# Gated cross-attention followed by an expert-choice mixture-of-experts feed-forward layer

A Trainium2 kernel in raw Bass, and a series of changes to it. Each change is traced through the code, then its result is given.

The kernel runs one instruction stream per engine in a `nc.Block()`, and explicit semaphores order all engines and DMAs. A prelude transposes the context, projects keys and values and prepares the first query chunk. Attention then runs over `NC` = 4 chunks with two head groups each, where the tensor engine interleaves scores, maxima and value products with short jobs in PSUM bank `JOB`, the scalar engine takes exponentials and copies, and the vector engine does maxima, splits, normalisation and layer norms. The sync engine stores the attention result and the normalised rows. After that each expert's 512 chosen rows are gathered by indirect DMA on GpSimd, passed through two matrix products and added into the output by an accumulating scatter.

## The inputs

The reference program's inputs, by name, type and shape:

~~~text
x: float32 [1, 2048, 256]
ctx_1024: float32 [1, 1601, 256]
g_xattn: float32 [1]
g_ffn: float32 [1]
L0_xattn_Wq: float32 [256, 32]
L0_xattn_bq: float32 [32]
L0_xattn_Wk: float32 [256, 32]
L0_xattn_bk: float32 [32]
L0_xattn_Wv: float32 [256, 32]
L0_xattn_bv: float32 [32]
L0_xattn_Wo: float32 [32, 256]
L0_xattn_bo: float32 [256]
L0_ffn_router_w: float32 [256, 8]
L0_ffn_router_b: float32 [8]
L0_ffn_w1: float32 [8, 256, 1024]
L0_ffn_b1: float32 [8, 1024]
L0_ffn_w2: float32 [8, 1024, 256]
L0_ffn_b2: float32 [8, 256]
~~~

## The kernel

This version passes the check below. Parts that the changes do not touch are left out, as marked.

~~~python
from contextlib import ExitStack
import numpy as np
import concourse.bass as bass
from concourse import mybir
F32 = mybir.dt.float32
F32R = mybir.dt.float32r
BF16 = mybir.dt.bfloat16
F16 = mybir.dt.float16
I32 = mybir.dt.int32
U32 = mybir.dt.uint32
ALU = mybir.AluOpType
ACT = mybir.ActivationFunctionType
AX = mybir.AxisListType
P = 128
S = 2048
D = 256
KEYS = 1601
NH = 8
HD = 4
E = 8
TOPK = 512
FF = 1024
EPS = 1e-5
SCALE = 1.0 / np.sqrt(np.float32(D / NH))
QT = S // P
NC = 4
CT = QT // NC
CW = CT * P
NKT = -(-KEYS // P)
FULLKT = KEYS // P
KREST = KEYS - FULLKT * P
HG = 4
NG = NH // HG
KB = [(0, 512), (512, 512), (1024, 512), (1536, KREST)]
NKB = len(KB) * NG
MAXW = 401
MAXSTEP = 400
HALVES = CT * HG * 2
KROW_M = 24
BITS = 30
BIG = 4096.0
KD = D // P
NF = FF // P
NT = TOPK // P
C_ID, C_SEL, C_LOW, C_GRP = 0, 128, 256, 384
C_MASK = 512
C_HEAD = 517
C_PT = 521
C_ONE = C_PT + 2 * QT
C_ALL = C_ONE + 128
C_IOTA = C_ALL
C_END = C_IOTA + TOPK
# ... lines 53 to 75 left out
def build(nc, x, ctxt, g_x, g_f, Wq, bq, Wk, bk, Wv, bv, Wo, bo, rw, rb, w1, b1, w2, b2, cf, cbits, out, x2d):
# ... lines 77 to 84 left out
    with es:
        def sb(name, shape, dt=F32):
            return es.enter_context(nc.sbuf_tensor(name, shape, dt))
        def sem(name):
            return es.enter_context(nc.semaphore(name))
# ... lines 90 to 109 left out
        def ar(name, shape, dt=F32):
            return arena.enter_context(nc.sbuf_tensor(name, shape, dt))
# ... lines 112 to 149 left out
        with nc.sbuf_tensor("ctx_sb", [P, NKT, D], F32) as ctx_sb, nc.sbuf_tensor("ctxT", [P, KD, KEYS], F32) as ctxT:
# ... lines 151 to 192 left out
        ps = es.enter_context(nc.psum_tensor("ps", [P, 8, 512], F32))
        PV, JOB = 6, 7
# ... lines 195 to 202 left out
        s_v, s_vp = sem("v_projected"), sem("v_ready")
        s_st1, s_mv1, s_ve1, s_rs1, s_xn = [sem(n) for n in ("ln1_stats", "ln1_mean_var", "ln1_var_eps", "ln1_rstd", "ln1_out")]
        s_st2, s_mv2, s_ve2, s_rs2, s_x2 = [sem(n) for n in ("ln2_stats", "ln2_mean_var", "ln2_var_eps", "ln2_rstd", "ln2_out")]
        s_xb = sem("x_plus_bo")
        s_T, s_Tt, s_Q = sem("xn_transposed"), sem("xn_taken"), sem("q_projected")
        s_xf, s_c1, s_t1, s_c2, s_rows, s_kpad = [sem(n) for n in ("qk_biased", "qk_high", "qk_rest", "qk_middle", "qk_rows", "k_padded")]
        s_mm, s_mr, s_nm, s_mhi, s_mp, s_mpl, s_qf = [sem(n) for n in ("max_scores", "max_reduced", "max_negated", "max_high", "max_parts", "max_placed", "q_full")]
        s_sc, s_ex, s_pv, s_o = sem("scores"), sem("probs_ready"), sem("pv_done"), sem("o_taken")
        s_S, s_rec, s_on = sem("rowsum_spread"), sem("rowsum_inverse"), sem("o_normalised")
        s_W, s_x1, s_X, s_Xt, s_R, s_lgT, s_L, s_lg = [sem(n) for n in ("wo_done", "x1_ready", "x2_transposed", "x2T_taken", "router_done", "logitsT", "logits_transposed", "logits")]
        s_out1, s_x2st = sem("x1_stored"), sem("x2_stored")
        s_b1p, s_b1t = sem("b1_transposed"), sem("b1_ready")
        s_dve = sem("vector_chain")
# ... lines 216 to 219 left out
        s_oh, s_sl, s_slt, s_idx, s_idxt = [sem(n) for n in ("onehots", "slots", "slots_taken", "indices", "indices_taken")]
        s_ip, s_ig = sem("put_indices"), sem("get_indices")
        s_gat, s_tr, s_th, s_tl = sem("rows_gathered"), sem("rows_transposed"), sem("rows_high"), sem("rows_low")
        s_w1in, s_w2in, s_w1h, s_w1l, s_w2h, s_w2l = [sem(n) for n in ("w1_in", "w2_in", "w1_high", "w1_low", "w2_high", "w2_low")]
        s_W1, s_hf, s_hh, s_hl = sem("up_done"), sem("h_ready"), sem("h_high"), sem("h_low")
        s_W2, s_bi, s_eo, s_put = sem("down_done"), sem("b2_added"), sem("expert_out"), sem("rows_added")
        block = es.enter_context(nc.Block())
        def kt_rows(kt):
            return P if kt < FULLKT else KREST
        def at_least(eng, s, n):
            if isinstance(n, int) and n <= 0:
                return
            eng.wait_ge(s, n)
        def apart(eng, s, n):
            at_least(eng, s, n)
            if not isinstance(n, int):
                eng.nop(nofuse=True)
        MS = NKT - 2
        def halves_of(kt):
            return range(HALVES * min(kt, MS) // MS, HALVES * min(kt + 1, MS) // MS)
        @block.sync
        def _(sp):
            sp.dma_start(cst[:, :], cf).then_inc(s_cst, 16)
            for j in range(3):
                sp.dma_start(ctx_sb[:, 4 * j:4 * j + 4, :], ctx_v[:, 4 * j:4 * j + 4, :]).then_inc(s_ctx[j], 16)
            sp.dma_start(ctx_sb[0:KREST, FULLKT, :], ctxt[0, FULLKT * P:KEYS, :]).then_inc(s_ctx[3], 16)
            for t, w in ((wk_sb, Wk), (wq_sb, Wq), (wv_sb, Wv)):
                sp.dma_start(t[:, :, :], w.rearrange("(k p) n -> p k n", p=P)).then_inc(s_wts, 16)
            for j, b in enumerate((bq, bk, bv)):
# ... lines 249 to 265 left out
            with sp.Fori(0, NC) as c:
                sp.wait_ge(s_x1, 2 * c + 2)
                sp.dma_start(out_v[:, bass.ts(c, CT), :], xs[:, bass.ts(c, CT), :]).then_inc(s_out1, 16)
                sp.wait_ge(s_x2, c + 1)
                sp.dma_start(x2_v[:, bass.ts(c, CT), :], x2[:, :, :]).then_inc(s_x2st, 16)
            with sp.Fori(1, E) as e:
                sp.wait_ge(s_w1h, e)
# ... lines 273 to 276 left out
                sp.dma_start(w2raw[:, :, :], w2_v[:, bass.ds(e, 1), :, :]).then_inc(s_w2in, 16)
            sp.wait_ge(s_out1, 16 * NC)
            sp.wait_ge(s_x2st, 16 * NC)
            sp.wait_ge(s_put, 16 * NT * E)
        @block.gpsimd
        def _(pool):
            nc.gpsimd.memset(wo_r[:, :, :], 0.0)
            nc.gpsimd.memset(mhalfp[:, :], -0.5)
            nc.gpsimd.memset(wqr[:, :, :, :], 0.0)
            nc.gpsimd.memset(wkr[:, :, :, :], 0.0)
            nc.gpsimd.memset(bqkr[:, :, :], 0.0).then_inc(s_zero, 1)
            nc.gpsimd.memset(mparts[:, :, :, :], 0.0).then_inc(s_zero, 1)
            nc.gpsimd.memset(vp[:, :, :, :, :], 0.0).then_inc(s_zero, 1)
            def rstd(c, mv, rs, s_mv, s_ve, s_rs, s_used):
                pool.wait_ge(s_mv, c + 1)
                apart(pool, s_used, c)
                nc.gpsimd.tensor_scalar(rs[:, :], mv[:, :, 1], EPS, None, ALU.add).then_inc(s_ve, 1)
                apart(pool, s_ve, c + 1)
                nc.gpsimd.tensor_tensor(rs[:, :], rs[:, :], mhalfp[:, :], ALU.pow).then_inc(s_rs, 1)
            def add_bo(c):
                apart(pool, s_xn, c + 1)
                nc.gpsimd.tensor_tensor(xs[:, bass.ts(c, CT), :], xs[:, bass.ts(c, CT), :],
                                        bob[:, :].unsqueeze(1).to_broadcast([P, CT, D]), ALU.add).then_inc(s_xb, 1)
            rstd(0, mv1, rstd1, s_mv1, s_ve1, s_rs1, s_xn)
            pool.wait_ge(s_bob, 1)
            add_bo(0)
            def chunk(i, last, first):
                if not last:
                    rstd(i + 1, mv1, rstd1, s_mv1, s_ve1, s_rs1, s_xn)
                    add_bo(i + 1)
                if not first:
                    rstd(i - 1, mv2, rstd2, s_mv2, s_ve2, s_rs2, s_x2)
            chunk(0, False, True)
            with pool.Fori(1, NC - 1) as i:
                chunk(i, False, False)
            chunk(NC - 1, True, False)
            rstd(NC - 1, mv2, rstd2, s_mv2, s_ve2, s_rs2, s_x2)
            def w1_low(e):
                pool.wait_ge(s_w1h, e + 1)
                nc.gpsimd.tensor_tensor(w1l[:, :, :], w1raw[:, :, :], w1h[:, :, :].bitcast(F32), ALU.subtract).then_inc(s_w1l, 1)
            def w2_low(e):
                pool.wait_ge(s_w2h, e + 1)
                nc.gpsimd.tensor_tensor(w2l[:, :, :], w2raw[:, :, :], w2h[:, :, :].bitcast(F32), ALU.subtract).then_inc(s_w2l, 1)
            def gather(e):
                pool.wait_ge(s_idx, e + 1)
                nc.gpsimd.tensor_copy(idx_get[:, :], idx_new[:, :]).then_inc(s_ig, 1)
                pool.wait_ge(s_ig, e + 1)
                for t in range(NT):
                    nc.gpsimd.indirect_dma_start(
                        out=toks[:, t, :], out_offset=None, in_=x2d,
                        in_offset=bass.IndirectOffsetOnAxis(ap=idx_get[:, t:t + 1], axis=0)).then_inc(s_gat, 16)
            def scatter(e):
                for t in range(NT):
                    apart(pool, s_eo, NT * e + t + 1)
                    nc.gpsimd.indirect_dma_start(
                        out=out_rows, out_offset=bass.IndirectOffsetOnAxis(ap=idx_put[:, t:t + 1], axis=0),
                        in_=eo[:, t, :], in_offset=None, compute_op=ALU.add).then_inc(s_put, 16)
            w1_low(0)
            pool.wait_ge(s_x2st, 16 * NC)
            gather(0)
            w2_low(0)
            pool.wait_ge(s_out1, 16 * NC)
            with pool.Fori(0, E - 1) as e:
                pool.wait_ge(s_idx, e + 2)
                pool.wait_ge(s_put, 16 * NT * e)
                apart(pool, s_gat, 16 * NT * (e + 1))
                nc.gpsimd.tensor_copy(idx_put[:, :], idx_get[:, :]).then_inc(s_ip, 1)
                apart(pool, s_ip, e + 1)
                nc.gpsimd.tensor_copy(idx_get[:, :], idx_new[:, :]).then_inc(s_ig, 1)
                pool.wait_ge(s_ig, e + 2)
                apart(pool, s_tr, KD * (e + 1))
                for t in range(NT):
                    nc.gpsimd.indirect_dma_start(
                        out=toks[:, t, :], out_offset=None, in_=x2d,
                        in_offset=bass.IndirectOffsetOnAxis(ap=idx_get[:, t:t + 1], axis=0)).then_inc(s_gat, 16)
                w1_low(e + 1)
                scatter(e)
                w2_low(e + 1)
            pool.wait_ge(s_put, 16 * NT * (E - 1))
            nc.gpsimd.tensor_copy(idx_put[:, :], idx_get[:, :]).then_inc(s_ip, 1)
            pool.wait_ge(s_ip, E)
            scatter(E - 1)
        @block.scalar
        def _(act):
            act.wait_ge(s_gate, 48)
            nc.scalar.activation(tg[:, :], gates[:, :], ACT.Tanh).then_inc(s_tg, 1)
            def take(dst, src, s):
                return nc.scalar.activation(dst, src, ACT.Copy).then_inc(s, 1)
            def qk_bias(n, g, w, col, bank, s_ready, cnt_ready):
                act.wait_ge(s_ready, cnt_ready)
                at_least(act, s_rows, n - 1)
                nc.scalar.activation(xf[:, g, 0:w], ps[:, bank, 0:w], ACT.Identity,
                                     bias=biasqk[:, col:col + 1]).then_inc(s_xf, 1)
            for j in range(4):
                for k in range(KD):
                    n = KD * j + k
                    act.wait_ge(s_ct, n + 1)
                    w = KB[j][1]
                    take(ctxT[:, k, 512 * j:512 * j + w], ps[:, n % 4, 0:w], s_ctt)
                if j == 0:
                    act.wait_ge(s_bias, 1)
                for g in range(NG):
                    n = NG * j + g
                    qk_bias(n, g, KB[j][1], NG + g, 4 + g, s_kp, n + 1)
            def take_T(c):
                for k in range(KD):
                    act.wait_ge(s_T, KD * c + k + 1)
                    if k == 0:
                        at_least(act, s_Q, NG * c)
                    take(xnT[:, k, :], job, s_Tt)
            take_T(0)
            for g in range(NG):
                qk_bias(NKB + g, g, CW, g, JOB, s_Q, g + 1)
            def exps(c, g, kt, i0):
                w = kt_rows(kt)
                step = NKT * (2 * c + g) + kt
                par = (NKT * g + kt) % 2
                for hh in range(HG):
                    act.wait_ge(s_sc, HG * step + hh + 1)
                    if hh == 0:
                        at_least(act, s_pv, step - 1)
                    nc.scalar.activation(probs[0:w, par, hh, :], ps[0:w, hh % 2, :], ACT.Exp,
                                         scale=float(SCALE)).then_inc(s_ex, 1)
            def take_o(u, g):
                act.wait_ge(s_pv, NKT * (u + 1))
                at_least(act, s_on, u - 1)
                take(osb[:, g, :], ps[:, PV, :], s_o)
            def take_X(c):
                for k in range(KD):
                    act.wait_ge(s_X, KD * c + k + 1)
                    if k == 0:
                        at_least(act, s_R, c)
                    take(x2T[:, k, :], job, s_Xt)
            def take_R(c):
                act.wait_ge(s_R, c + 1)
                at_least(act, s_L, c)
                nc.scalar.activation(lgT[:, :], ps[0:E, JOB, :], ACT.Identity, bias=rb_sb[:, :]).then_inc(s_lgT, 1)
            def chunk(i, first, last):
                for g in range(NG):
                    for kt in range(NKT):
                        exps(i, g, kt, i)
                        if kt == 0 and not (first and g == 0):
                            take_o(2 * i + g - 1, (g - 1) % 2)
                        if g == 0 and not last:
                            if kt == 2:
                                act.wait_ge(s_T, KD * (i + 1) + 1)
                                at_least(act, s_Q, NG * (i + 1))
                                take(xnT[:, 0, :], job, s_Tt)
                            if kt == 3:
                                act.wait_ge(s_T, KD * (i + 1) + 2)
                                take(xnT[:, 1, :], job, s_Tt)
                            if kt in (4, 5):
                                qk_bias(NKB + NG * (i + 1) + kt - 4, kt - 4, CW, kt - 4, JOB, s_Q,
                                        NG * (i + 1) + kt - 4 + 1)
                        if g == 1 and not first:
                            if kt in (3, 4):
                                act.wait_ge(s_X, KD * (i - 1) + kt - 3 + 1)
                                if kt == 3:
                                    at_least(act, s_R, i - 1)
                                take(x2T[:, kt - 3, :], job, s_Xt)
                            if kt == 6:
                                take_R(i - 1)
            chunk(0, True, False)
            with act.Fori(1, NC - 1) as i:
                chunk(i, False, False)
            chunk(NC - 1, False, True)
            take_o(2 * NC - 1, 1)
            def w1_high(e):
                act.wait_ge(s_w1in, 16 * (e + 1))
                take(w1h[:, :, :], w1raw[:, :, :], s_w1h)
            def w2_high(e):
                act.wait_ge(s_w2in, 16 * (e + 1))
                take(w2h[:, :, :], w2raw[:, :, :], s_w2h)
# ... lines 450 to 455 left out
            def rows_high(e):
                for k in range(KD):
                    act.wait_ge(s_tr, KD * e + k + 1)
                    take(tokh[:, k, :], ps[:, 1 + k, :], s_th)
            rows_high(0)
            def expert(e, more):
# ... lines 462 to 475 left out
                for t in range(NT):
# ... lines 477 to 480 left out
                    nc.scalar.activation(eo[:, t, :], biased[:, t % 2, :], ACT.Copy,
                                         scale=gall[:, bass.ds(e, 1), t]).then_inc(s_eo, 1)
            expert(0, True)
            with act.Fori(1, E - 1) as e:
                expert(e, True)
            expert(E - 1, False)
        @block.vector
        def _(dve):
            chain = [0]
            def link(ins):
                chain[0] += 1
                ins.then_inc(s_dve, 1)
                dve.wait_ge(s_dve, chain[0])
# ... lines 494 to 509 left out
                    last = nc.vector.tensor_copy(
                        bqkr[:, NG * j + g, :].rearrange("p (h j d) -> p h j d", h=HG, d=HD)[:, :, 0:6, :],
                        bias_sb[:, 32 * j + 16 * g:32 * j + 16 * g + 16].rearrange("p (h d) -> p h d", d=HD).unsqueeze(2).to_broadcast([1, HG, 6, HD]))
            last.then_inc(s_wrep, 1)
            dve.wait_ge(s_biasp, 1)
            nc.vector.tensor_copy(biasqk[:, 0:NG], job[:, 0:NG])
            nc.vector.tensor_scalar(biasqk[:, NG:2 * NG], job[:, NG:2 * NG], cst[:, C_MASK + 4:C_MASK + 5], None,
                                    ALU.add).then_inc(s_bias, 1)
            def ln_stats(c, src, st, mv, s_st, s_mv, s_used):
                for t in range(CT):
                    last = nc.vector.bn_stats(st[:, t, :], src(t))
                last.then_inc(s_st, 1)
                at_least(dve, s_used, c)
                apart(dve, s_st, c + 1)
                for t in range(CT):
                    last = nc.vector.bn_aggr(mv[:, t, :], st[:, t, :])
                last.then_inc(s_mv, 1)
            def ln_apply(c, src, dst, mv, rs, s_rs, s_done):
                dve.wait_ge(s_rs, c + 1)
                for t in range(CT):
                    last = nc.vector.tensor_scalar(dst[:, t, :], src(t), mv[:, t, 0:1], rs[:, t:t + 1], ALU.subtract, ALU.mult)
                last.then_inc(s_done, 1)
            def xs_tile(c):
                return lambda t: xs[:, bass.ds(CT * c + t, 1), :]
            def ln1_stats(c):
                apart(dve, s_rs1, c)
                ln_stats(c, xs_tile(c), stats1, mv1, s_st1, s_mv1, s_xn)
            def ln1_apply(c):
                at_least(dve, s_T, KD * c)
                ln_apply(c, xs_tile(c), xn, mv1, rstd1, s_rs1, s_xn)
            def ln2_stats(c):
                dve.wait_ge(s_x1, 2 * c + 2)
                apart(dve, s_rs2, c)
                ln_stats(c, xs_tile(c), stats2, mv2, s_st2, s_mv2, s_x2)
            def ln2_apply(c):
                at_least(dve, s_X, KD * c)
                if not (isinstance(c, int) and c == 0):
                    dve.wait_ge(s_x2st, 16 * c)
                ln_apply(c, xs_tile(c), x2, mv2, rstd2, s_rs2, s_x2)
            def split(n, half, w, mask, dst):
                dve.wait_ge(s_xf, n + 1)
                src = xf[:, half, 0:w]
                nc.vector.tensor_copy(c1[:, 0:w], src).then_inc(s_c1, 1)
                dve.wait_ge(s_c1, n + 1)
                nc.vector.scalar_tensor_tensor(t1[:, 0:w], c1[:, 0:w], cst[:, C_MASK + mask:C_MASK + mask + 1], src,
                                               ALU.mult, ALU.add).then_inc(s_t1, 1)
                dve.wait_ge(s_t1, n + 1)
                nc.vector.tensor_copy(c2[:, 0:w], t1[:, 0:w]).then_inc(s_c2, 1)
                dve.wait_ge(s_c2, n + 1)
                nc.vector.scalar_tensor_tensor(dst, c2[:, 0:w], cst[:, C_MASK + mask + 1:C_MASK + mask + 2], t1[:, 0:w],
                                               ALU.mult, ALU.add).then_inc(s_rows, 1)
# ... lines 561 to 577 left out
            def max_half(u, j):
                dve.wait_ge(s_mm, HALVES * u + j + 1)
                b = 2 + 2 * (j % 2)
                nc.vector.tensor_reduce(mhalf[:, j:j + 1], ps[:, b:b + 2, 0:MAXW], AX.XY, ALU.max).then_inc(s_mr, 1)
            def max_parts(u):
                dve.wait_ge(s_mr, HALVES * (u + 1))
                nc.vector.tensor_reduce(nmax[:, :], mhalf[:, :].rearrange("p (n h) -> p n h", h=2), AX.X, ALU.max,
                                        negate=True).then_inc(s_nm, 1)
                dve.wait_ge(s_nm, u + 1)
                at_least(dve, s_mpl, u)
                nm = nmax[:, :].rearrange("p (t h) -> p t h", h=HG)
                nc.vector.tensor_copy(mparts[:, :, :, KROW_M], nm).then_inc(s_mhi, 1)
                dve.wait_ge(s_mhi, u + 1)
                nc.vector.tensor_tensor(mparts[:, :, :, KROW_M + 1], nm, mparts[:, :, :, KROW_M], ALU.subtract).then_inc(s_mp, 1)
            def q_full(u, c, g):
                dve.wait_ge(s_mpl, u + 1)
                at_least(dve, s_sc, HG * NKT * (u - 1))
                nc.vector.tensor_tensor(qfull[:, g, :], job, qrows[:, g, bass.ts(c, CW)], ALU.add).then_inc(s_qf, 1)
            def normalise(u, c, g):
                dve.wait_ge(s_S, u + 1)
                nc.vector.reciprocal(rec[:, :], job).then_inc(s_rec, 1)
                dve.wait_ge(s_rec, u + 1)
                at_least(dve, s_W, 2 * c)
                nc.vector.tensor_tensor(onT[:, g, :], osb[:, g, :], rec[:, :], ALU.mult).then_inc(s_on, 1)
            def residual(c, j):
                dve.wait_ge(s_W, 2 * c + j + 1)
                dve.wait_ge(s_xb, c + 1)
                rows = xs[:, bass.ds(CT * c + 2 * j, 2), :]
                nc.vector.scalar_tensor_tensor(rows, job.rearrange("p (t d) -> p t d", t=2), tg[:, 0:1], rows,
                                               ALU.mult, ALU.add).then_inc(s_x1, 1)
            def take_L(c):
                dve.wait_ge(s_L, c + 1)
                nc.vector.tensor_copy(lg[:, bass.ts(c, CT), :], job[:, 0:CT * E].rearrange("p (t e) -> p t e", e=E)).then_inc(s_lg, 1)
            dve.wait_ge(s_zero, 2)
# ... lines 612 to 623 left out
            def chunk(i, first, last):
                for g in range(NG):
                    u = 2 * i + g
                    for kt in range(NKT):
                        if not (last and g == 1):
                            for j in halves_of(kt):
                                max_half(u + 1, j)
                        if kt == 1 and not (first and g == 0):
                            normalise(u - 1, (u - 1) // 2 if isinstance(i, int) else i - 1 + g, (g - 1) % 2)
                        if g == 0 and not last:
                            if kt == 0:
                                if first:
                                    for c in range(1, NC):
                                        dve.wait_ge(s_x[c], 16)
                                ln1_stats(i + 1)
                            if kt == 1:
                                ln1_apply(i + 1)
                            if kt in (4, 5):
                                split(NKB + NG * (i + 1) + kt - 4, kt - 4, CW, 0, qrows[:, kt - 4, bass.ts(i + 1, CW)])
                        if g == 0 and not first:
                            if kt in (7, 8):
                                residual(i - 1, kt - 7)
                            if kt == 9:
                                ln2_stats(i - 1)
                            if kt == 10:
                                ln2_apply(i - 1)
                        if g == 1 and not first and kt == 8:
                            take_L(i - 1)
                        if kt == MS - 1 and not (last and g == 1):
                            max_parts(u + 1)
                    if not (last and g == 1):
                        q_full(u + 1, i + g, (g + 1) % 2)
            chunk(0, True, False)
            with dve.Fori(1, NC - 1) as i:
                chunk(i, False, False)
            chunk(NC - 1, False, True)
            c = NC - 1
            normalise(2 * NC - 1, c, 1)
            residual(c, 0)
            residual(c, 1)
            ln2_stats(c)
            ln2_apply(c)
            dve.wait_ge(s_b1p, 1)
            nc.vector.tensor_copy(b1T[:, :], ps[:, 2, 0:E * NF]).then_inc(s_b1t, 1)
            take_L(c)
            dve.wait_ge(s_lg, NC)
            dve.wait_ge(s_out1, 16 * NC)
            dve.wait_ge(s_x2st, 16 * NC)
            link(nc.vector.tensor_reduce(rmax[:, :], lg[:, :, :], AX.X, ALU.max))
            nc.vector.tensor_tensor(rex[:, :, :], lg[:, :, :], rmax[:, :].unsqueeze(2).to_broadcast([P, QT, E]),
                                    ALU.subtract).then_inc(s_rd, 1)
            nc.vector.memset(thr[:, :], 0)
            nc.vector.memset(onesw[:, :], 1.0)
            nc.vector.tensor_copy(dat[:, :, :, 0:2], cst[:, C_PT:C_PT + 2 * QT].rearrange("p (t j) -> p t j", j=2)
                                  .unsqueeze(1).to_broadcast([P, E, QT, 2]))
            dve.wait_ge(s_re, 1)
            link(nc.vector.tensor_reduce(rsum[:, :], rex[:, :, :], AX.X, ALU.add))
            link(nc.vector.reciprocal(rsum[:, :], rsum[:, :]))
            nc.vector.tensor_tensor(score[:, :, :], rex[:, :, :].rearrange("p t e -> p e t"),
                                    rsum[:, :].unsqueeze(1).to_broadcast([P, E, QT]), ALU.mult).then_inc(s_score, 1)
# ... lines 684 to 724 left out
            def onehots(e, ts):
                for t in ts:
                    if t == 0:
                        at_least(dve, s_sl, e)
                    ins = nc.vector.tensor_scalar(onehot[:, t, :], iota_h[:, :], pos[:, bass.ds(QT * e + t, 1)], None, ALU.is_equal)
                    if t == QT - 1:
                        ins.then_inc(s_oh, 1)
            s_slot = s_dve
            ch = chain[0]
            def slots(e):
                dve.wait_ge(s_sl, e + 1)
                nc.vector.tensor_copy(slot[:, :, :], ps[:, 0, 0:5 * NT].rearrange("p (t j) -> p t j", j=5)).then_inc(s_slt, 1)
                dve.wait_ge(s_slt, e + 1)
                at_least(dve, s_ig, e)
                nc.vector.scalar_tensor_tensor(idx_new[:, :], slot[:, :, 0], float(QT), slot[:, :, 1], ALU.mult, ALU.add).then_inc(s_idx, 1)
                nc.vector.tensor_tensor(gsum[:, :], slot[:, :, 2], slot[:, :, 3], ALU.add).then_inc(s_dve, 1)
                dve.wait_ge(s_dve, ch + 2 * e + 1)
                nc.vector.tensor_tensor(gsum[:, :], gsum[:, :], slot[:, :, 4], ALU.add).then_inc(s_dve, 1)
                dve.wait_ge(s_dve, ch + 2 * e + 2)
                nc.vector.tensor_scalar(gall[:, bass.ds(e, 1), :], gsum[:, :].unsqueeze(1), tg[:, 1:2], None, ALU.mult)
            def rows_low(e):
                for k in range(KD):
                    dve.wait_ge(s_th, KD * e + k + 1)
                    nc.vector.tensor_tensor(tokl[:, k, :], ps[:, 1 + k, :], tokh[:, k, :].bitcast(F32), ALU.subtract).then_inc(s_tl, 1)
# ... lines 749 to 777 left out
        def _(pe):
            mm = nc.tensor.matmul
            pe.wait_ge(s_wrep, 1)
            for j in range(2 * NG):
                last = mm(job[:, j:j + 1], bqkr[:, j, :], cst[0:1, C_ONE:C_ONE + 1], start=True, stop=True)
            last.then_inc(s_biasp, 1)
            def k_project(j, g):
                lo, w = KB[j]
                n = NG * j + g
                pe.wait_ge(s_ctt, KD * (j + 1))
                at_least(pe, s_xf, n - 1)
                for k in range(KD):
                    last = mm(ps[:, 4 + g, 0:w], wkr[:, k, g, :], ctxT[:, k, lo:lo + w], start=(k == 0), stop=(k == KD - 1))
                last.then_inc(s_kp, 1)
            def transpose_xn(c, k):
                pe.wait_ge(s_xn, c + 1)
                for t in range(CT):
                    last = nc.tensor.transpose(job[:, P * t:P * t + P], xn[:, t, P * k:P * k + P], ident)
                last.then_inc(s_T, 1)
            def q_project(c, g):
                pe.wait_ge(s_Tt, KD * (c + 1))
                for k in range(KD):
                    last = mm(job, wqr[:, k, g, :], xnT[:, k, :], start=(k == 0), stop=(k == KD - 1))
                last.then_inc(s_Q, 1)
            for j in range(4):
                for k in range(KD):
                    n = KD * j + k
                    pe.wait_ge(s_ctx[j], 16)
                    at_least(pe, s_ctt, n - 3)
                    for t in range(4 if j < 3 else 1):
                        w = kt_rows(4 * j + t)
                        last = nc.tensor.transpose(ps[:, n % 4, P * t:P * t + w], ctx_sb[0:w, 4 * j + t, P * k:P * k + P],
                                                   cst[0:w, C_ID:C_ID + w])
                    last.then_inc(s_ct, 1)
                if j >= 1:
                    for g in range(NG):
                        k_project(j - 1, g)
            for g in range(NG):
                k_project(3, g)
            pe.wait_ge(s_bias, 1)
            for k in range(KD):
                at_least(pe, s_Tt, k)
                transpose_xn(0, k)
            for g in range(NG):
                at_least(pe, s_xf, NKB + g if g else 0)
                q_project(0, g)
            for kt in range(NKT):
                w = kt_rows(kt)
                o = ps[0:w, PV, 32 * kt:32 * kt + 32]
                for k in range(KD):
                    mm(o, ctxT[:, k, P * kt:P * kt + w], wv_sb[:, k, :], start=(k == 0), stop=False)
                last = mm(o, cst[0:1, C_ONE:C_ONE + w], bias_sb[0:1, 64:96], start=False, stop=True)
            last.then_inc(s_v, 1)
            def max_scores(u, c, g, j):
                t, hh, half = j // (2 * HG), (j // 2) % HG, j % 2
                if j == 0:
                    pe.wait_ge(s_rows, NKB + u + 1)
                at_least(pe, s_mr, HALVES * u + j - 1)
                q = qrows[:, g, bass.ds(CW * c + P * t, P)]
                for b in range(2):
                    lo = MAXSTEP * (2 * half + b)
                    last = mm(ps[:, 2 + 2 * (j % 2) + b, 0:MAXW], q, kpad[:, HG * g + hh, lo:lo + MAXW], start=True, stop=True)
                last.then_inc(s_mm, 1)
            def place_max(u):
                pe.wait_ge(s_mp, u + 1)
                for t in range(CT):
                    last = mm(job[:, P * t:P * t + P], mparts[:, t, :, :].rearrange("p h r -> p (h r)"), ident_bf[:, :], start=True, stop=True)
                last.then_inc(s_mpl, 1)
            def pv(step, c, g, kt):
                w = kt_rows(kt)
                par = (NKT * g + kt) % 2
                pe.wait_ge(s_ex, HG * (step + 1))
                if kt == 0:
                    at_least(pe, s_o, 2 * c + g)
                for hh in range(HG):
                    last = mm(ps[32 * hh:32 * hh + 32, PV, :], vp[0:w, kt, g, hh, :], probs[0:w, par, hh, :],
                              start=(kt == 0), stop=(kt == NKT - 1))
                last.then_inc(s_pv, 1)
            def spread_sums(u, g):
                pe.wait_ge(s_o, u + 1)
                mm(job, cst[:, C_SEL:C_SEL + P], osb[:, g, :], start=True, stop=True).then_inc(s_S, 1)
            def wo(c, j):
                if j == 0:
                    pe.wait_ge(s_on, 2 * c + 2)
                for t in range(2):
                    for g in range(NG):
                        a = P * (2 * j + t)
                        last = mm(job[:, D * t:D * t + D], onT[:, g, a:a + P], wo_r[:, g, :], start=(g == 0), stop=(g == NG - 1))
                last.then_inc(s_W, 1)
            def transpose_x2(c, k):
                pe.wait_ge(s_x2, c + 1)
                for t in range(CT):
                    last = nc.tensor.transpose(job[:, P * t:P * t + P], x2[:, t, P * k:P * k + P], ident)
                last.then_inc(s_X, 1)
            def router(c):
                pe.wait_ge(s_Xt, KD * (c + 1))
                for k in range(KD):
                    last = mm(job[0:E, :], rw_sb[:, k, :], x2T[:, k, :], start=(k == 0), stop=(k == KD - 1))
                last.then_inc(s_R, 1)
            def transpose_logits(c):
                apart(pe, s_lgT, c + 1)
                for t in range(CT):
                    last = nc.tensor.transpose(job[:, E * t:E * t + E], lgT[:, P * t:P * t + P], cst[0:E, C_ID:C_ID + E])
                last.then_inc(s_L, 1)
            pe.wait_ge(s_kpad, NKB)
            pe.wait_ge(s_bf, 1)
            pe.wait_ge(s_xf, NKB + NG)
            for j in range(HALVES):
                max_scores(0, 0, 0, j)
            pe.wait_ge(s_vp, 1)
            pe.wait_ge(s_rwts, 176)
            place_max(0)
            def chunk(i, first, last_):
                owner = [(s_qf, 2 * i + 1)]
                def short(fn, reader, *a):
                    at_least(pe, *owner[0])
                    fn(*a)
                    owner[0] = reader
                for g in range(NG):
                    u = 2 * i + g
                    pe.wait_ge(s_qf, u + 1)
                    for kt in range(NKT):
                        w = kt_rows(kt)
                        step = NKT * u + kt
                        halves = [] if last_ and g == 1 else list(halves_of(kt))
                        for hh in range(HG):
                            at_least(pe, s_ex, HG * step + hh - 1)
                            mm(ps[0:w, hh % 2, :], kpad[:, HG * g + hh, P * kt:P * kt + w], qfull[:, g, :],
                               start=True, stop=True).then_inc(s_sc, 1)
                            if hh == 1 and not (first and g == 0 and kt == 0):
                                if kt == 0:
                                    pv(step - 1, i + g - 1, (g - 1) % 2, NKT - 1)
                                else:
                                    pv(step - 1, i, g, kt - 1)
                            elif halves:
                                j = halves.pop(0)
                                max_scores(u + 1, i + g, (g + 1) % 2, j)
                        for j in halves:
                            max_scores(u + 1, i + g, (g + 1) % 2, j)
                        if kt == 1 and not (first and g == 0):
                            short(spread_sums, (s_rec, u), u - 1, (g - 1) % 2)
                        if g == 0 and not last_:
                            if kt in (2, 3):
                                short(transpose_xn, (s_Tt, KD * (i + 1) + kt - 2 + 1), i + 1, kt - 2)
                            if kt in (4, 5):
                                short(q_project, (s_xf, NKB + NG * (i + 1) + kt - 4 + 1), i + 1, kt - 4)
                        if g == 0 and not first and kt in (7, 8):
                            short(wo, (s_x1, 2 * (i - 1) + kt - 7 + 1), i - 1, kt - 7)
                        if g == 1 and not first:
                            if kt in (3, 4):
                                short(transpose_x2, (s_Xt, KD * (i - 1) + kt - 3 + 1), i - 1, kt - 3)
                            if kt == 6:
                                short(router, (s_lgT, i), i - 1)
                            if kt == 8:
                                short(transpose_logits, (s_lg, i), i - 1)
                    if not (last_ and g == 1):
                        short(place_max, (s_qf, u + 2), u + 1)
                return owner[0]
# ... lines 936 to 957 left out
            with pe.Fori(0, BITS) as b:
                pe.wait_ge(s_cnt, b + 1)
                mm(ps[:, 1, 0:1], grp_bf[:, :], cnt[:, :], start=True, stop=True).then_inc(s_tot, 1)
            pe.wait_ge(s_dthr, 1)
            mm(ps[:, 2, 0:P], cst[:, C_ONE:C_ONE + P], dthr[:, :], start=True, stop=True).then_inc(s_thrb, 1)
            pe.wait_ge(s_gteq, 1)
            mm(ps[:, 3, 0:256], low_bf[:, :], gteq[:, :, :].rearrange("p j n -> p (j n)"), start=True, stop=True)
            mm(ps[:, 4, 0:P], ones_bf[:, :], gteq[:, 0, :], start=True, stop=True).then_inc(s_rank, 1)
            pe.wait_ge(s_pos, 1)
            def fill_slots(e):
                pe.wait_ge(s_oh, e + 1)
                at_least(pe, s_slt, e)
                for s in range(NT):
                    for t in range(QT):
                        last = mm(ps[:, 0, 5 * s:5 * s + 5], onehot[:, t, P * s:P * s + P],
                                  dat[:, bass.ds(e, 1), t, :], start=(t == 0), stop=(t == QT - 1))
                last.then_inc(s_sl, 1)
            def transpose_rows(e):
                pe.wait_ge(s_gat, 16 * NT * (e + 1))
                at_least(pe, s_tl, KD * e)
                for k in range(KD):
                    for t in range(NT):
                        last = nc.tensor.transpose(ps[:, 1 + k, P * t:P * t + P], toks[:, t, P * k:P * k + P], ident)
                    last.then_inc(s_tr, 1)
            fill_slots(0)
            fill_slots(1)
# ... lines 984 to 1015 left out
INS = ["x", "ctx_1024", "g_xattn", "g_ffn", "L0_xattn_Wq", "L0_xattn_bq", "L0_xattn_Wk", "L0_xattn_bk", "L0_xattn_Wv",
       "L0_xattn_bv", "L0_xattn_Wo", "L0_xattn_bo", "L0_ffn_router_w", "L0_ffn_router_b", "L0_ffn_w1", "L0_ffn_b1",
       "L0_ffn_w2", "L0_ffn_b2"]
def kernel(**inputs):
    import concourse.bacc as bacc
    from concourse.bass_utils import run_bass_kernel_spmd
    nc = bacc.Bacc("TRN2", target_bir_lowering=False, num_devices=1)
    arrays = {f"in_{n}": np.ascontiguousarray(inputs[n]) for n in INS}
    arrays["in_consts"], arrays["in_bits"] = constants()
    args = [nc.dram_tensor(n, a.shape, mybir.dt.from_np(a.dtype), kind="ExternalInput").ap() for n, a in arrays.items()]
    out = nc.dram_tensor("out", (1, S, D), F32, kind="ExternalOutput").ap()
    x2d = nc.dram_tensor("x2_rows", (S, D), F32, kind="Internal").ap()
    build(nc, *args, out, x2d)
    r = run_bass_kernel_spmd(nc, [arrays], core_ids=[0])
    return r.results[0]["out"]
~~~

## The check

Each version is built for the chip and then run in the instruction-level simulator with its race detector on. The run must end, and the outputs must be finite and agree with the reference within bounds. A version can fail by a data race (a PSUM bank conflict among them), a semaphore race, a deadlock, NaN or inf, wrong values, a read of memory that it has not written, or a refusal by the build. The simulator fills memory that was never written with NaN and refuses most reads of bytes that still belong to an earlier tile.

## Change 1, to the kernel above

~~~diff
--- before.py
+++ after.py
@@ -230,10 +230,6 @@
             if isinstance(n, int) and n <= 0:
                 return
             eng.wait_ge(s, n)
-        def apart(eng, s, n):
-            at_least(eng, s, n)
-            if not isinstance(n, int):
-                eng.nop(nofuse=True)
         MS = NKT - 2
         def halves_of(kt):
             return range(HALVES * min(kt, MS) // MS, HALVES * min(kt + 1, MS) // MS)
@@ -289,12 +285,12 @@
             nc.gpsimd.memset(vp[:, :, :, :, :], 0.0).then_inc(s_zero, 1)
             def rstd(c, mv, rs, s_mv, s_ve, s_rs, s_used):
                 pool.wait_ge(s_mv, c + 1)
-                apart(pool, s_used, c)
+                at_least(pool, s_used, c)
                 nc.gpsimd.tensor_scalar(rs[:, :], mv[:, :, 1], EPS, None, ALU.add).then_inc(s_ve, 1)
-                apart(pool, s_ve, c + 1)
+                pool.wait_ge(s_ve, c + 1)
                 nc.gpsimd.tensor_tensor(rs[:, :], rs[:, :], mhalfp[:, :], ALU.pow).then_inc(s_rs, 1)
             def add_bo(c):
-                apart(pool, s_xn, c + 1)
+                pool.wait_ge(s_xn, c + 1)
                 nc.gpsimd.tensor_tensor(xs[:, bass.ts(c, CT), :], xs[:, bass.ts(c, CT), :],
                                         bob[:, :].unsqueeze(1).to_broadcast([P, CT, D]), ALU.add).then_inc(s_xb, 1)
             rstd(0, mv1, rstd1, s_mv1, s_ve1, s_rs1, s_xn)
@@ -327,7 +323,7 @@
                         in_offset=bass.IndirectOffsetOnAxis(ap=idx_get[:, t:t + 1], axis=0)).then_inc(s_gat, 16)
             def scatter(e):
                 for t in range(NT):
-                    apart(pool, s_eo, NT * e + t + 1)
+                    pool.wait_ge(s_eo, NT * e + t + 1)
                     nc.gpsimd.indirect_dma_start(
                         out=out_rows, out_offset=bass.IndirectOffsetOnAxis(ap=idx_put[:, t:t + 1], axis=0),
                         in_=eo[:, t, :], in_offset=None, compute_op=ALU.add).then_inc(s_put, 16)
@@ -339,12 +335,12 @@
             with pool.Fori(0, E - 1) as e:
                 pool.wait_ge(s_idx, e + 2)
                 pool.wait_ge(s_put, 16 * NT * e)
-                apart(pool, s_gat, 16 * NT * (e + 1))
+                pool.wait_ge(s_gat, 16 * NT * (e + 1))
                 nc.gpsimd.tensor_copy(idx_put[:, :], idx_get[:, :]).then_inc(s_ip, 1)
-                apart(pool, s_ip, e + 1)
+                pool.wait_ge(s_ip, e + 1)
                 nc.gpsimd.tensor_copy(idx_get[:, :], idx_new[:, :]).then_inc(s_ig, 1)
                 pool.wait_ge(s_ig, e + 2)
-                apart(pool, s_tr, KD * (e + 1))
+                pool.wait_ge(s_tr, KD * (e + 1))
                 for t in range(NT):
                     nc.gpsimd.indirect_dma_start(
                         out=toks[:, t, :], out_offset=None, in_=x2d,
@@ -519,8 +515,8 @@
                 for t in range(CT):
                     last = nc.vector.bn_stats(st[:, t, :], src(t))
                 last.then_inc(s_st, 1)
+                dve.wait_ge(s_st, c + 1)
                 at_least(dve, s_used, c)
-                apart(dve, s_st, c + 1)
                 for t in range(CT):
                     last = nc.vector.bn_aggr(mv[:, t, :], st[:, t, :])
                 last.then_inc(s_mv, 1)
@@ -532,14 +528,14 @@
             def xs_tile(c):
                 return lambda t: xs[:, bass.ds(CT * c + t, 1), :]
             def ln1_stats(c):
-                apart(dve, s_rs1, c)
+                at_least(dve, s_rs1, c)
                 ln_stats(c, xs_tile(c), stats1, mv1, s_st1, s_mv1, s_xn)
             def ln1_apply(c):
                 at_least(dve, s_T, KD * c)
                 ln_apply(c, xs_tile(c), xn, mv1, rstd1, s_rs1, s_xn)
             def ln2_stats(c):
                 dve.wait_ge(s_x1, 2 * c + 2)
-                apart(dve, s_rs2, c)
+                at_least(dve, s_rs2, c)
                 ln_stats(c, xs_tile(c), stats2, mv2, s_st2, s_mv2, s_x2)
             def ln2_apply(c):
                 at_least(dve, s_X, KD * c)
@@ -819,6 +815,8 @@
                 at_least(pe, s_Tt, k)
                 transpose_xn(0, k)
             for g in range(NG):
+                k_project(3, g)
+            for g in range(NG):
                 at_least(pe, s_xf, NKB + g if g else 0)
                 q_project(0, g)
             for kt in range(NKT):
@@ -875,7 +873,7 @@
                     last = mm(job[0:E, :], rw_sb[:, k, :], x2T[:, k, :], start=(k == 0), stop=(k == KD - 1))
                 last.then_inc(s_R, 1)
             def transpose_logits(c):
-                apart(pe, s_lgT, c + 1)
+                pe.wait_ge(s_lgT, c + 1)
                 for t in range(CT):
                     last = nc.tensor.transpose(job[:, E * t:E * t + E], lgT[:, P * t:P * t + P], cst[0:E, C_ID:C_ID + E])
                 last.then_inc(s_L, 1)
~~~

The change replaces the `apart` helper with plain waits, dropping its nops, swaps two waits in `ln_stats`, and adds a second `k_project(3, g)` loop before `q_project(0, g)`. Two things are to be checked: whether every instruction after consecutive register-valued waits still builds and obeys each wait, and whether the repeated writes to `ps[:, 4 + g]` follow `qk_bias`'s reads and the extra `s_kp` counts release nothing early.

`apart` issued `at_least` and, for a register count, `eng.nop(nofuse=True)`, which carries neither wait nor `then_inc`. Each replacement keeps the semaphore, count and engine. The kernel already places three register waits directly before an instruction: `ln2_apply` in the vector loop waits on `s_X`, `s_x2st` and `s_rs2`, then issues `tensor_scalar`. The longest new run, `s_idx`, `s_put`, `s_gat` on GpSimd, is also three. In `ln_stats` both waits still precede `bn_aggr`, and both counts come from vector instructions issued before the two waits, so all waits hold.

The first loops raise `s_kp` to `NKB` = 8, and `qk_bias` awaits 1 to 8. The repeat stands behind `at_least(pe, s_Tt, k)` with k = 1. The first `s_Tt` increment comes from `take_T(0)`, issued after `qk_bias` 6 and 7; the Trainium skill's page "PSUM — Partial Sum Buffer" calls the scalar queue strict FIFO. Banks 4 and 5 are therefore already read and every `s_kp` wait passed when counts 9 and 10 arrive. `max_scores` overwrites those banks later on the same engine with `start=True`.

Verdict: it passes the check.

Result: the version passed the check.

## Change 2, to the kernel above

~~~diff
--- before.py
+++ after.py
@@ -381,8 +381,6 @@
             def take_T(c):
                 for k in range(KD):
                     act.wait_ge(s_T, KD * c + k + 1)
-                    if k == 0:
-                        at_least(act, s_Q, NG * c)
                     take(xnT[:, k, :], job, s_Tt)
             take_T(0)
             for g in range(NG):
@@ -399,7 +397,6 @@
                                          scale=float(SCALE)).then_inc(s_ex, 1)
             def take_o(u, g):
                 act.wait_ge(s_pv, NKT * (u + 1))
-                at_least(act, s_on, u - 1)
                 take(osb[:, g, :], ps[:, PV, :], s_o)
             def take_X(c):
                 for k in range(KD):
~~~

The change removes the scalar engine's wait on `s_Q` in `take_T` and its wait on `s_on` in `take_o`. Two things are to be checked: whether `normalise` has finished reading `osb[:, g, :]` before `take_o` overwrites it two units later, and whether every call of `take_T` writes `xnT` only when no earlier `q_project` still has to read it.

For u >= 2, `take_o(u, g)` overwrites what `normalise(u - 2)` reads. It still waits for `s_pv` at `NKT * (u + 1)`, which is 13(u + 1). In unit u the tensor engine runs `short(spread_sums, (s_rec, u), u - 1, (g - 1) % 2)` at kt 1, and the unit's next `short`, at kt 2, 3 or 7, waits for `s_rec` at u. That count comes from the reciprocal in `normalise(u - 1)`, queued on the vector engine after the `osb` read of `normalise(u - 2)`. The Trainium skill's page "PSUM — Partial Sum Buffer" calls that queue strict FIFO. The `pv` issued at kt 12 of unit u comes after the `s_rec` wait, and `s_pv` cannot reach 13(u + 1) without it, so the read is over.

`take_T` is called as `take_T(0)`. There `NG * c` is 0 and `at_least` returns without a wait, so the removed line issued nothing. `q_project(0, g)`, the first reader of `xnT`, itself waits for `s_Tt` at 2. Later chunks copy inline in `chunk` and keep `at_least(act, s_Q, NG * (i + 1))`.

Verdict: it passes the check.

Result: the version passed the check.

## Change 3, on top of change 1

~~~diff
--- before.py
+++ after.py
@@ -663,8 +663,6 @@
             nc.vector.tensor_copy(b1T[:, :], ps[:, 2, 0:E * NF]).then_inc(s_b1t, 1)
             take_L(c)
             dve.wait_ge(s_lg, NC)
-            dve.wait_ge(s_out1, 16 * NC)
-            dve.wait_ge(s_x2st, 16 * NC)
             link(nc.vector.tensor_reduce(rmax[:, :], lg[:, :, :], AX.X, ALU.max))
             nc.vector.tensor_tensor(rex[:, :, :], lg[:, :, :], rmax[:, :].unsqueeze(2).to_broadcast([P, QT, E]),
                                     ALU.subtract).then_inc(s_rd, 1)
@@ -808,8 +806,6 @@
                 if j >= 1:
                     for g in range(NG):
                         k_project(j - 1, g)
-            for g in range(NG):
-                k_project(3, g)
             pe.wait_ge(s_bias, 1)
             for k in range(KD):
                 at_least(pe, s_Tt, k)
~~~

The change removes the vector engine's waits on `s_out1` and `s_x2st` before the routing reductions, and the earlier of the two `k_project(3, g)` loops. Two things are to be checked: whether the buffers written from `rmax` onward share no bytes with `xs` or `x2` while their stores run, and whether `transpose_xn`'s `s_Tt` waits and `qk_bias`'s `s_kp` waits can all be met in the remaining order.

The removed waits stood after `dve.wait_ge(s_lg, NC)`, which needs `take_L` for all four chunks. The stores they awaited begin behind `sp.wait_ge(s_x1, 2 * c + 2)`, so after a chunk's `residual`. Reductions and stores both lie beyond the prelude, so shared bytes matter only if the engines leave it, and the second place decides that.

There the surviving `k_project(3, g)` loop follows the `transpose_xn(0, k)` loop. The tensor engine projects blocks 0 to 2, which brings `s_kp` to 6, passes `transpose_xn(0, 0)` and stops at `at_least(pe, s_Tt, k)` with k = 1. The scalar engine, in its pass j = 3, stands in `qk_bias` with n = 6 and waits for `s_kp` at 7. `take_T(0)`, which gives the first `s_Tt`, is queued behind that call.

Count 7 of `s_kp` thus needs the loop behind the `s_Tt` wait, and count 1 of `s_Tt` needs the scalar call that awaits count 7. `s_xf` stays at 6, so the vector engine, waiting for 7 in `split`, never comes to the reductions.

Verdict: it deadlocks.

Result: the version deadlocked.

~~~text
DeadlockException: Deadlock detected!
simulate(): machine quiescent with 17 timeline(s) still parked — deadlock:
  core 0 I-148: parked on SemWait { wait: SyncWait { sync_type: semaphore, id: 127, ant_name: Some("ln1_mean_var"), wait_mode: sem_ge_imm, wait_value: Some(2), wait_reg: None }, receive_overhead_ns: 8 }
  core 0 I-1839: parked on SemWait { wait: SyncWait { sync_type: semaphore, id: 140, ant_name: Some("qk_biased"), wait_mode: sem_ge_imm, wait_value: Some(7), wait_reg: None }, receive_overhead_ns: 7 }
  core 0 I-1841: parked on DeviceAcquire { device: Engine { engine: DVE, component: WAIT_STAGE }, role: OTHER, parts: DeviceParts { mask: 65535, mode: 0 } }
  core 0 I-1843: parked on DeviceAcquire { device: Engine { engine: DVE, component: WAIT_STAGE }, role: OTHER, parts: DeviceParts { mask: 65535, mode: 0 } }
[cut]
~~~
